# A change to a kernel

A Trainium2 kernel in raw Bass. Each change is traced through the code before it is run; then its result is given, and at the end why.

## The inputs

From the reference program:

~~~python
kernel_name = 'mk_perceiver_d1_seqx_r4_40e0aa'
~~~

The reference program's inputs, by name, type and shape:

~~~text
x: float32 [64, 32, 512]
ctx_512: float32 [64, 257, 128]
L0_xattn_Wq: float32 [2048, 512]
L0_xattn_w_kc_q: float32 [16, 128, 384]
L0_xattn_w_kc_kv: float32 [16, 128, 128]
L0_xattn_W_qr: float32 [16, 384, 64]
L0_xattn_W_kr: float32 [16, 128, 64]
L0_xattn_Wo: float32 [512, 2048]
L0_attn_basis_q: float32 [64, 512]
L0_attn_phase_q: float32 [512, 64]
L0_attn_amp_q: float32 [512, 64]
L0_attn_basis_k: float32 [64, 512]
L0_attn_phase_k: float32 [512, 64]
L0_attn_amp_k: float32 [512, 64]
L0_attn_basis_v: float32 [64, 512]
L0_attn_phase_v: float32 [512, 64]
L0_attn_amp_v: float32 [512, 64]
L0_attn_basis_o: float32 [64, 512]
L0_attn_phase_o: float32 [512, 64]
L0_attn_amp_o: float32 [512, 64]
L0_ffn_amp_w: float32 [512, 512]
L0_ffn_amp_b: float32 [512]
L0_ffn_ph_w: float32 [512, 512]
L0_ffn_ph_b: float32 [512]
L0_ffn_ent_w: float32 [2, 512, 2048]
L0_ffn_ent_b: float32 [2, 2048]
L0_ffn_ent_pw: float32 [2, 2048, 512]
L0_ffn_ent_pb: float32 [2, 512]
L0_ffn_path_w: float32 [2, 2, 512, 512]
L0_ffn_path_b: float32 [2, 2, 512]
L0_ffn_phase: float32 [2, 2, 512]
L0_ffn_ln3_g: float32 [2, 512]
L0_ffn_ln3_b: float32 [2, 512]
L0_ffn_ln4_g: float32 [2, 512]
L0_ffn_ln4_b: float32 [2, 512]
~~~

## The kernel

This version passes the check below. Parts that the changes do not touch are left out, as marked.

~~~python
from contextlib import ExitStack
import numpy as np
import concourse.bass as bass
from concourse import mybir
ALU = mybir.AluOpType
ACT = mybir.ActivationFunctionType
F32 = mybir.dt.float32
F32R = mybir.dt.float32r
AX_X = mybir.AxisListType.X
P = 128
B, S, D = 64, 32, 512
L, DC = 257, 128
H, K = 16, 128
DQ, R = 384, 64
HARM, HD = 64, 32
FE = 2048
TILES = B * S // P
BT = P // S
# ... lines 19 to 21 left out
HG = 4
EPS = 1e-5
PI = float(np.pi)
def wait(engine, sem, value):
    if isinstance(value, int) and value <= 0:
        return
    engine.wait_ge(sem, value)
# ... lines 29 to 41 left out
def low_part(nc, low, value, high):
    return nc.vector.tensor_tensor(low, value, high.bitcast(F32), ALU.subtract)
def query_path(nc, x_s, early, w_qr, w_kr, late, angle_q, centre_q, x1, spare, crossing, ident, eps, w_vo_dram, q_dram):
    with ExitStack() as ctx:
# ... lines 46 to 48 left out
        def sem(name):
            handle = ctx.enter_context(nc.semaphore(name))
            used.append(handle.num)
            return handle
# ... lines 53 to 215 left out
        def _(dve):
# ... lines 217 to 237 left out
            def rotate(i, J, k):
# ... lines 239 to 245 left out
                nc.vector.tensor_tensor(rot[:, k % 2], weight, angles, ALU.mult).then_inc(rot_ready, 1)
            def split_rot(n, k):
                dve.wait_ge(rot_rounded, n + 1)
                wait(dve, multiplied, n - 1)
                low_part(nc, rot_parts[1][:, k % 2], rot[:, k % 2], rot_parts[0][:, k % 2]).then_inc(rot_split, 1)
# ... lines 251 to 256 left out
            def split_vo(i, J):
                dve.wait_ge(vo_rounded, 2 * i + J + 1)
                low_part(nc, w_vo[1][:, J], ps[:, VO_BANK], w_vo[0][:, J]).then_inc(vo_split, 1)
# ... lines 260 to 318 left out
        def _(pe):
# ... lines 320 to 362 left out
            def carry(i, J, sign):
# ... lines 364 to 368 left out
                if first(i) and J == 1 and sign == 0:
                    pe.wait_ge(x_split, TILES)
# ... lines 371 to 417 left out
        def _(act):
            def normalise_group(g):
                act.wait_ge(x_measured, 4 * g + 4)
                nc.scalar.activation(deviation[:], moments[:, :, 1], ACT.Sqrt, bias=eps[:]).then_inc(x_rooted, 1)
# ... lines 422 to 425 left out
            def round_x(t):
                act.wait_ge(x_turned, t + 1)
                nc.scalar.activation(x_place(x_t[0], t), flipped(t), ACT.Copy).then_inc(x_rounded, 1)
            def round_keys(i, e):
                act.wait_ge(key_ready, 4 * i + e + 1)
                wait(act, multiplied, 8 * i + e - 3)
                nc.scalar.activation(key_parts[0][:, e], turned_raw[:, e % 2], ACT.Copy).then_inc(key_rounded, 1)
            def round_wq(i, ab):
                act.wait_ge(early_loaded[ab], 16 * (i + 1))
                wait(act, projected, 8 * i - 1 + ab)
                nc.scalar.activation(wq_parts[0][:, ab], raw_early[:, ab, 0:D].rearrange("p (c k) -> p c k", c=CD), ACT.Copy).then_inc(wq_rounded, 1)
            def round_rot(n, k):
                act.wait_ge(rot_ready, n + 1)
                wait(act, multiplied, n - 1)
                nc.scalar.activation(rot_parts[0][:, k % 2], rot[:, k % 2], ACT.Copy).then_inc(rot_rounded, 1)
            def copy_p(U, ab):
                act.wait_ge(multiplied, 4 * U + 2 * ab + 1)
                wait(act, m_stored, 4 * (U - 1) + 2 * ab + 2)
                nc.scalar.activation(p_sb[:, ab], ps[:, P_BANK], ACT.Copy).then_inc(p_copied, 1)
            def store_a(U, ab, sign):
                act.wait_ge(projected, 4 * U + 2 * sign + ab + 1)
                wait(act, reduced, 4 * (U - 1) + 2 * sign + 2)
                nc.scalar.activation(q_sb[:, ab, sign], ps[:, A_BANK + ab], ACT.Copy).then_inc(a_stored, 1)
            def store_qr(U, sign):
                act.wait_ge(reduced, 4 * U + 2 * sign + 2)
                wait(act, carried, 4 * (U - 1) + 2 * sign + 2)
                nc.scalar.activation(qr_sb[:, sign].rearrange("p b s -> p s b"), ps[:, QR_BANK].rearrange("p (s b) -> p s b", s=G),
                                     ACT.Copy).then_inc(qr_stored, 1)
            def store_qc(U, J, sign):
                base = BASES[J][sign]
                for ab in range(2):
# ... lines 457 to 460 left out
                    nc.scalar.activation(staged[:, :, ab, base:base + G], ps[:, QC_BANK + ab].rearrange("p (b s) -> p b s", b=B),
                                         ACT.Copy).then_inc(qc_stored, 1)
            def store_vo(i, J):
                act.wait_ge(vo_done, 2 * i + J + 1)
                wait(act, w_vo_out[J], 32 * i)
                nc.scalar.activation(w_vo[0][:, J], ps[:, VO_BANK], ACT.Copy).then_inc(vo_rounded, 1)
# ... lines 467 to 522 left out
            act.dma_start(angle[:], angle_q).then_inc(angle_loaded, 16)
            act.dma_start(raw_qr[:, 0].rearrange("p c r -> p (c r)"), w_qr[0]).then_inc(qr_loaded[0], 16)
            act.dma_start(centre[:], centre_q).then_inc(centre_loaded, 16)
            act.dma_start(raw_early[:, 0], early[0]).then_inc(early_loaded[0], 16)
# ... lines 527 to 546 left out
HOLO = CD * 3 * HARM + D
class HoloWeights:
    def __init__(self, spare, amp_nat, phase_nat, basis_o, amp_o, phase_o):
        self.amp_nat, self.phase_nat, self.basis_o, self.amp_o, self.phase_o = amp_nat, phase_nat, basis_o, amp_o, phase_o
# ... lines 551 to 553 left out
    def load(self, sp, loaded):
        nat = HOLO - D
        sp.dma_start(self.phase[:, 0:nat], self.phase_nat.rearrange("p t i -> p (t i)")).then_inc(loaded, 16)
        sp.dma_start(self.phase[:, nat:], self.phase_o).then_inc(loaded, 16)
        sp.dma_start(self.amp[:, 0:nat], self.amp_nat.rearrange("p t i -> p (t i)")).then_inc(loaded, 16)
        sp.dma_start(self.amp[:, nat:], self.amp_o).then_inc(loaded, 16)
        sp.dma_start(self.basis_out, self.basis_o).then_inc(loaded, 16)
class Crossing:
    def __init__(self, nc, ctx, cache_t, rope_kv):
        sb = lambda n, s: ctx.enter_context(nc.sbuf_tensor(n, s, F32))
        sem = lambda n: ctx.enter_context(nc.semaphore(n))
        self.cache_t, self.rope_kv = cache_t, rope_kv
# ... lines 566 to 579 left out
    def load(self, sp, b, u):
        at = bass.ds(b, 1)
        sp.dma_start(self.raw[u], self.cache_t[at].rearrange("b d l -> d (b l)")).then_inc(self.raw_loaded[u], 16)
        half = DC // 2
        for lo, hi in ((0, half), (half, 0)):
            sp.dma_start(self.swapped[u][lo:lo + half], self.cache_t[at, hi:hi + half].rearrange("b d l -> d (b l)")).then_inc(self.raw_loaded[u], 16)
    def first_queries(self, sp, q_dram):
        for u in range(2):
            sp.dma_start(self.q[:, u, 0:(H - 2) * S], q_dram[u, :, 0:H - 2].rearrange("d h s -> d (h s)")).then_inc(self.q_loaded[u], 16)
    W_VO_GROUPS = [0, H // 2, H - 2, H]
    def output_weights(self, sp, w_vo_dram, k):
        at = slice(self.W_VO_GROUPS[k], self.W_VO_GROUPS[k + 1])
        for part in range(2):
            sp.dma_start(self.w_vo[part][:, at].bitcast(F32), w_vo_dram[part][:, at]).then_inc(self.w_vo_loaded[k], 16)
    def rotate_first(self, nc, pool, part):
        pool.wait_ge(self.table_loaded, 16)
        pool.wait_ge(self.raw_loaded[0], 48)
        nc.gpsimd.tensor_tensor(part[:, 0], self.raw[0], self.table[:, 0], ALU.mult).then_inc(self.pool_chained, 1)
        nc.gpsimd.tensor_tensor(part[:, 1], self.swapped[0], self.table[:, 1], ALU.mult).then_inc(self.pool_chained, 1)
        pool.wait_ge(self.pool_chained, 2)
        nc.gpsimd.tensor_tensor(self.keys[:], part[:, 0], part[:, 1], ALU.add).then_inc(self.rotated, 1)
    def first(self, sp):
# ... lines 602 to 608 stand in the diff
        sem = lambda n: ctx.enter_context(nc.semaphore(n))
        CH = H // HG
        STEPS = 2 * BT
        PAIRS = 2 * B
        END = L - 1
        raw_later, swapped_later = sb("c_raw_later", [P, BT - 2, L]), sb("c_swapped_later", [P, BT - 2, L])
        crossing.raw += [raw_later[:, u] for u in range(BT - 2)]
        crossing.swapped += [swapped_later[:, u] for u in range(BT - 2)]
        table, raw, swapped = crossing.table, crossing.raw, crossing.swapped
        table_loaded, raw_loaded = crossing.table_loaded, crossing.raw_loaded
        part = sb("c_part", [P, 2, L])
# ... lines 620 to 625 stand in the diff
        total = sb("c_total", [P, 2, 2])
        inverse = sb("c_inverse", [P, 2, 2])
        e = sb("c_e", [P, 2, 2, L])
        e_t = pair("c_e_t", [P, 2, 2, H * S])
        ends = sb("c_ends", [P, 2, CH])
        ends_spread = sb("c_ends_spread", [P, 2, P * CH])
        whole = sb("c_whole", [P, 2, H * S])
        mixed = pair("c_mixed", [P, 2, H, BT, S])
        w_vo, w_vo_loaded = crossing.w_vo, crossing.w_vo_loaded
        scratch = sb("c_scratch", [P, D])
        row_sum, neg_mean, squares = (sb(f"c_{n}", [P, 1]) for n in ("row_sum", "neg_mean", "squares"))
        sc_ps = ctx.enter_context(nc.psum_tensor("c_sc_ps", [P, 4, D], F32))
# ... lines 638 to 647 stand in the diff
        ends_stored, ends_back = ([sem(f"c_{n}{v}") for v in range(2)] for n in ("ends_stored", "ends_back"))
        mix_done, mix_taken, mix_rounded, mix_split = (sem(f"c_{n}") for n in ("mix_done", "mix_taken", "mix_rounded", "mix_split"))
        warmed, rooted, inverted = sem("c_warmed"), sem("c_rooted"), sem("c_inverted")
        holo_loaded, holo_stepped, holo_cosined, holo_weighed = (sem(f"c_holo_{n}") for n in ("loaded", "stepped", "cosined", "weighed"))
        out_done, out_free, centred, squared, kept = (sem(f"c_{n}") for n in ("out_done", "out_free", "centred", "squared", "kept"))
        block = ctx.enter_context(nc.Block())
        q_in = q_dram.rearrange("b d h s -> b d (h s)")
        x_tiles = x.rearrange("(t p) d -> t p d", p=P)
        staged = x1[:, TILES // 2:].rearrange("p t d -> p (t d)").rearrange("p (b x) -> p b x", b=B)
# ... lines 657 to 666 left out
        def known(i, least):
            return not isinstance(i, int) or i >= least
        @block.sync
        def _(sp):
            def spread_ends(i, u):
                b, v = BT * i + u, u % 2
                at = bass.ds(b, 1)
                wait(sp, mix_taken, b - 1)
                sp.wait_ge(ended, 2 * b + 2)
# ... lines 676 to 684 stand in the diff
                    if isinstance(b, int) and b < 2:
                        continue
                    wait(sp, scored, 2 * (b - BT) + 2)
                    sp.dma_start(q[u][:, 0:(H - 2) * S], q_in[bass.ds(b, 1), :, 0:(H - 2) * S].rearrange("b d x -> d (b x)")).then_inc(q_loaded[u], 16)
                    sp.dma_start(q[u][:, (H - 2) * S:], staged[:, bass.ds(b, 1)].rearrange("p b x -> p (b x)")).then_inc(q_loaded[u], 16)
                    if known(i, 1):
                        spread_ends(i - 1, u)
                if isinstance(i, int) and i == TILES - 1:
                    for u in range(BT):
# ... lines 694 to 704 stand in the diff
        def _(pool):
            pool.sem_clear(left_counted)
            pool.wait_ge(table_loaded, 16)
            def rotate(b, u, tile_of_b):
                pool.wait_ge(raw_loaded[u], 48 * (tile_of_b + 1))
                nc.gpsimd.tensor_tensor(part[:, 0], raw[u], table[:, 0], ALU.mult).then_inc(pool_chained, 1)
# ... lines 711 to 720 stand in the diff
                if half == 0:
                    wait(pool, ends_stored[v], 32 * i + 16 * (u // 2))
                nc.gpsimd.tensor_tensor(ends[:, v, 2 * half:2 * half + 2], e[:, half, :, END], inverse[:, half], ALU.mult).then_inc(ended, 1)
            def split_mixed(b, u, w):
                pool.wait_ge(mix_rounded, b + 1)
# ... lines 726 to 731 stand in the diff
                    b = BT * i + u
# ... lines 733 to 738 stand in the diff
            split_mixed(B - 1, BT - 1, 1)
        @block.vector
        def _(dve):
            def find_peak(n, v):
                dve.wait_ge(scored, n + 1)
                wait(dve, exped, n - 1)
                nc.vector.tensor_reduce(peak[:, v], sc_ps[:, 2 * v:2 * v + 2, 0:L], AX_X, ALU.max, negate=True).then_inc(peaked, 1)
            def normalise(n, v):
# ... lines 747 to 749 left out
                dve.wait_ge(dve_chained, n + 1)
                nc.vector.tensor_tensor(e[:, v, :, 0:END], e[:, v, :, 0:END], inverse[:, v].unsqueeze(2).to_broadcast([P, 2, END]), ALU.mult).then_inc(normed, 1)
            def split_turned(n, u, half):
                dve.wait_ge(et_rounded, n + 1)
                at = slice(2 * P * half, 2 * P * (half + 1))
# ... lines 755 to 761 stand in the diff
                dve.wait_ge(ends_back[v], 32 * i + 16 * (u // 2) + 16)
                wait(dve, mix_split, b - 1)
                spread = ends_spread[:, v].rearrange("p (x c) -> p c x", c=CH)
                by_chunk = lambda a: a.rearrange("p (c x) -> p c x", c=CH)
                nc.vector.scalar_tensor_tensor(by_chunk(whole[:, v]), spread, kv_t[u][:, END:L], by_chunk(mix_ps[:]),
                                               ALU.mult, ALU.add).then_inc(mix_taken, 1)
            def add_out(t):
# ... lines 769 to 772 left out
                nc.vector.scalar_tensor_tensor(row, out_ps[:], 1.0, row, ALU.mult, ALU.add, accum_out=row_sum[:]).then_inc(out_free, 1)
                dve.wait_ge(out_free, t + 1)
                nc.vector.tensor_scalar(neg_mean[:], row_sum[:], -1.0 / D, None, ALU.mult).then_inc(centred, 1)
            def keep_moments(t):
                dve.wait_ge(squared, t + 1)
                nc.vector.tensor_copy(stat[:, 0, bass.ds(t, 1)], neg_mean[:])
                nc.vector.tensor_copy(stat[:, 1, bass.ds(t, 1)], squares[:]).then_inc(kept, 1)
            def tile(i, w):
                for j in range(STEPS):
                    n, u, half = STEPS * i + j, j // 2, j % 2
                    b = BT * i + u
                    more = not (isinstance(n, int) and n == PAIRS - 1)
                    if more:
                        find_peak(n + 1, 1 - half)
                    if half == 1 and (u or known(i, 1)):
                        add_end(i - (u == 0), (u - 1) % BT)
# ... lines 789 to 802 stand in the diff
            phase, nat = holo.phase, HOLO - D
            parts = [(phase[:, 0:nat], crossing.q[:].rearrange("p u x -> p (u x)")[:, 0:nat]), (phase[:, nat:], q_later[:, 0])]
            for angle, turns in parts:
                nc.vector.tensor_scalar(turns, angle, 1.0 / (2 * PI), MAGIC, ALU.mult, ALU.add).then_inc(holo_stepped, 1)
            dve.wait_ge(holo_stepped, 2)
            for angle, turns in parts:
                nc.vector.tensor_scalar(turns, turns, MAGIC, None, ALU.subtract).then_inc(holo_stepped, 1)
            for n, turn in enumerate((TURN_HI, TURN_LO)):
                dve.wait_ge(holo_stepped, 2 * n + 4)
                for angle, turns in parts:
                    nc.vector.scalar_tensor_tensor(angle, turns, -turn, angle, ALU.mult, ALU.add).then_inc(holo_stepped, 1)
            add_end(TILES - 1, BT - 1)
            dve.wait_ge(rooted, 1)
            nc.vector.reciprocal(stat[:, 1, 0:TILES - 2], stat[:, 1, 0:TILES - 2]).then_inc(inverted, 1)
# ... lines 817 to 819 left out
            nc.vector.tensor_tensor(holo.amp, holo.amp, holo.phase, ALU.mult).then_inc(holo_weighed, 1)
# ... lines 821 to 825 left out
        def _(act):
            def exponential(n, v):
# ... lines 828 to 830 left out
                for c in range(2):
                    last = nc.scalar.activation(e[:, v, c], sc_ps[:, 2 * v + c, 0:L], ACT.Exp, bias=peak[:, v, c:c + 1],
                                                accum_out=total[:, v, c:c + 1])
                last.then_inc(exped, 1)
            def round_turned(n, b, u, half):
                act.wait_ge(turned, n + 1)
                if half == 0:
                    wait(act, mix_done, b - 1)
# ... lines 839 to 847 stand in the diff
                    wait(act, out_done, t - 1)
                nc.scalar.activation(mixed[0][:, w, :, u], whole[:, u % 2].rearrange("p (h s) -> p h s", h=H), ACT.Copy).then_inc(mix_rounded, 1)
            def square_row(t):
                act.wait_ge(centred, t + 1)
                row = x1[:, bass.ds(t, 1)].rearrange("p t d -> p (t d)")
                if isinstance(t, int) and t == 0:
                    act.wait_ge(warmed, 1)
                nc.scalar.activation(scratch[:], row, ACT.Square, bias=neg_mean[:], accum_out=squares[:]).then_inc(squared, 1)
            def tile(i, w):
                for j in range(STEPS):
                    n, u, half = STEPS * i + j, j // 2, j % 2
                    b = BT * i + u
# ... lines 860 to 873 stand in the diff
            nc.scalar.activation(holo.phase, holo.phase, ACT.Abs).then_inc(holo_cosined, 1)
            act.wait_ge(holo_cosined, 1)
            nc.scalar.activation(holo.phase, holo.phase, ACT.Sin, bias=half_pi[:], scale=-1.0).then_inc(holo_cosined, 1)
            act.wait_ge(kept, TILES - 2)
            nc.scalar.activation(stat[:, 1, 0:TILES - 2], stat[:, 1, 0:TILES - 2], ACT.Sqrt, bias=eps[:], scale=1.0 / D).then_inc(rooted, 1)
            for t in (TILES - 2, TILES - 1):
                square_row(t)
        @block.tensor
        def _(pe):
            def score(n, b, t, u, half):
                if half == 0:
                    pe.wait_ge(q_loaded[u], queries_in(u, t))
                    pe.wait_ge(rotated_, b + 1)
                wait(pe, exped, n - 1)
                for c in range(2):
                    at = slice((2 * half + c) * P, (2 * half + c + 1) * P)
                    last = nc.tensor.matmul(sc_ps[:, 2 * half + c, 0:L], q[u][:, at], kv_t[u], start=True, stop=True)
                last.then_inc(scored, 1)
            def turn_weights(n, half):
                pe.wait_ge(normed, n + 1)
                wait(pe, et_split, n)
                for c in range(2):
# ... lines 896 to 907 stand in the diff
                wait(pe, mix_taken, b)
                for k in range(2):
                    last = multiply_parts(nc, mix_ps[:], [a[:, u, k] for a in kv], [a[:, u % 2, k] for a in e_t], k == 0, k == 1)
                last.then_inc(mix_done, 1)
            def project(t, w, heads):
# ... lines 913 to 915 left out
                for h in heads:
                    if h in crossing.W_VO_GROUPS:
                        pe.wait_ge(w_vo_loaded[crossing.W_VO_GROUPS.index(h)], 32)
# ... lines 919 to 924 left out
            def tile(i, w):
                for j in range(STEPS):
                    n, u, half = STEPS * i + j, j // 2, j % 2
                    b = BT * i + u
                    if not (isinstance(n, int) and n == PAIRS - 1):
                        ahead = (j + 1) % STEPS
# ... lines 931 to 938 stand in the diff
                        project(i - 2, w, shares[j])
                    if half == 0 and (u or known(i, 1)):
                        mix(b - 1, (u - 1) % BT)
            score(0, 0, 0, 0, 0)
            in_tiles(pe, tile)
            mix(B - 1, BT - 1)
            project(TILES - 2, 0, range(11, H))
            project(TILES - 1, 1, range(H))
# ... lines 947 to 949 left out
def self_attention(nc, x1, stat, holo, basis_t, bias, ident, eps, loads):
    with ExitStack() as ctx:
        sb = lambda n, s: ctx.enter_context(nc.sbuf_tensor(n, s, F32))
        sem = lambda n: ctx.enter_context(nc.semaphore(n))
# ... lines 954 to 1004 left out
        def _(sp):
            sp.dma_start(basis[:], basis_t).then_inc(basis_loaded, 16)
            loads.first(sp)
        @block.gpsimd
        def _(pool):
            def body(i):
                for v in range(2):
# ... lines 1012 to 1017 left out
                    nc.gpsimd.tensor_tensor(xn[:, v], row_of(t), stat[:, 0, bass.ds(t, 1)].to_broadcast([P, D]), ALU.add).then_inc(fetched, 1)
                    pool.wait_ge(fetched, t + 1)
                    nc.gpsimd.tensor_tensor(xn[:, v], xn[:, v], stat[:, 1, bass.ds(t, 1)].to_broadcast([P, D]), ALU.mult).then_inc(normed, 1)
            repeat(pool, TURNS, body)
        @block.tensor
        def _(pe):
# ... lines 1024 to 1068 left out
            def mix(t):
                for done in (e_out_a, e_out_d, z_out_a, z_out_d):
                    pe.wait_ge(done, t + 1)
                for h in range(HH):
                    half = h % 2
# ... lines 1074 to 1116 left out
        def _(dve):
# ... lines 1118 to 1125 left out
            def weigh(t, v):
                dve.wait_ge(exped, t + 1)
                nc.vector.tensor_reduce(total[:, v], e[:, v], AX_X, ALU.add).then_inc(summed, 1)
# ... lines 1129 to 1131 left out
                nc.vector.tensor_tensor(e[:, v], e[:, v], inverse[:, v].unsqueeze(2).to_broadcast([P, HH, S]), ALU.mult).then_inc(weighed, 1)
# ... lines 1133 to 1151 left out
            def add(t):
# ... lines 1153 to 1156 left out
                nc.vector.tensor_scalar(neg_mean[:], row_sum[:], -1.0 / D, None, ALU.mult).then_inc(centred, 1)
            def keep(t):
                dve.wait_ge(squared, t + 1)
                nc.vector.tensor_copy(stat[:, 0, bass.ds(t, 1)], neg_mean[:])
                nc.vector.tensor_copy(stat[:, 1, bass.ds(t, 1)], squares[:]).then_inc(kept, 1)
            dve.sem_inc(kept, 1)
            dve.wait_ge(rooted_last, 1)
            nc.vector.reciprocal(stat[:, 1, TILES - 2:], stat[:, 1, TILES - 2:]).then_inc(inverted_last, 1)
            dve.wait_ge(weights_done, 2)
            nc.vector.tensor_scalar(score_w[:].rearrange("p (t r) j -> p r t j", r=4),
                                    ps[0:HARM, 2:6, 0:4 * HARM].rearrange("p r (t j) -> p r t j", t=4),
                                    float(np.float32(1.0) / np.sqrt(np.float32(HD))), None, ALU.mult).then_inc(score_w_out, 1)
# ... lines 1169 to 1173 left out
        def _(act):
            def take_input(t):
                act.wait_ge(turned, t + 1)
                wait(act, reduced_done, t)
                nc.scalar.activation(xn_t[:], ps[:, T_BANK].rearrange("p (c x) -> p c x", c=CD), ACT.Copy).then_inc(turned_out, 1)
# ... lines 1179 to 1190 left out
            def step(t, v, new=True, mid=True, old=True, ahead=True):
                if new:
                    act.wait_ge(u_done, 2 * t + 1)
                    wait(act, scored, t)
                    nc.scalar.activation(u_sb[:, 0], ps[:, U_BANK].rearrange("p (k b s) -> p b k s", k=HG, b=BT), ACT.Copy).then_inc(u_out_a, 1)
# ... lines 1196 to 1207 left out
                if mid:
                    act.wait_ge(ro_done, 2 * t)
                    wait(act, out_done, t - 1)
                    nc.scalar.activation(ro_sb, ps[:, P_BANK, 0:P], ACT.Copy).then_inc(ro_out, 1)
                if new:
                    act.wait_ge(z_done, 2 * t + 2)
                    wait(act, ro_done, 2 * t)
                    nc.scalar.activation(z_sb[:, 8:16].rearrange("p h j -> p (h j)"), ps[:, Z_BANK + 1], ACT.Copy).then_inc(z_out_a, 1)
                if ahead:
                    take_reduced(t + 1, 1 - v)
            nc.scalar.activation(stat[:, 1, TILES - 2:], stat[:, 1, TILES - 2:], ACT.Sqrt, bias=eps[:], scale=1.0 / D).then_inc(rooted_last, 1)
            act.wait_ge(weights_done, 2)
            places = value_w[HARM:2 * HARM].rearrange("p (c cp k kp) j -> p c cp k kp j", c=2, cp=2, k=2)
            for r in range(4):
                for c in range(2):
                    nc.scalar.activation(places[:, c, r % 2, :, r // 2],
                                         ps[HARM:2 * HARM, VALUE_BANKS[r], c * 2 * HARM:(c + 1) * 2 * HARM].rearrange("p (k j) -> p k j", k=2),
                                         ACT.Copy).then_inc(value_w_out, 1)
# ... lines 1226 to 1232 left out
class FoldLoads:
    def __init__(self, nc, ctx, paths, ent_in, ent_out, path, columns):
        sb = lambda n, s: ctx.enter_context(nc.sbuf_tensor(n, s, F32))
        sem = lambda n: ctx.enter_context(nc.semaphore(n))
# ... lines 1237 to 1253 left out
def fold_weights(nc, loads, path, rows, x2, stat, eps, spare, half_pi, folded, bias, out_norm, ident, gate):
    PH = LAYERS + LAYERS * PW
    with ExitStack() as ctx:
        sb = lambda n, s: ctx.enter_context(nc.sbuf_tensor(n, s, F32))
        sem = lambda n: ctx.enter_context(nc.semaphore(n))
# ... lines 1259 to 1370 left out
        def _(dve):
# ... lines 1372 to 1376 left out
            def sum_entangled(l, ks):
                for k in ks:
# ... lines 1379 to 1383 left out
                    nc.vector.scalar_tensor_tensor(sum_, right[:, slot], at, sum_, ALU.mult, ALU.add).then_inc(accumulated, 1)
                    dve.wait_ge(accumulated, l * CF + k + 1)
            def split_matrix(j, n, m):
                dve.wait_ge(rounded, CD * n + m + 1)
                low_part(nc, folded[1][:, j, m], raw[:, j % 2, m], folded[0][:, j, m]).then_inc(split, 1)
            def finish(j, n):
                matrix = raw[:, j % 2]
                for m in range(CD):
# ... lines 1392 to 1399 left out
                    nc.vector.tensor_scalar(matrix[:, m], matrix[:, m], col[:, GAIN + j * CD + m:GAIN + j * CD + m + 1], None, ALU.mult).then_inc(gained, 1)
# ... lines 1401 to 1407 left out
            nc.vector.reciprocal(stat[:, 1], stat[:, 1]).then_inc(inverted, 1)
# ... lines 1409 to 1419 left out
            nc.vector.tensor_scalar(phases[:], phases[:], float(np.sqrt(2.0)), None, ALU.mult).then_inc(modulated, 1)
            dve.wait_ge(modulated, 1)
            for l in range(LAYERS):
                for p in range(PW):
                    at = slice(32 * p, 32 * p + 1)
                    nc.vector.tensor_tensor(acc[at, 2 * l + 1], acc[at, 2 * l + 1], phases[at, l * PW + p], ALU.mult).then_inc(rows_weighed, 1)
# ... lines 1426 to 1436 left out
class GateWeights:
    def __init__(self, nc, ctx, paths, gate_w, gate_b):
# ... lines 1439 to 1442 left out
        self.loaded, self.fetched, self.normed = (ctx.enter_context(nc.semaphore(f"e_{n}")) for n in ("loaded", "fetched", "normed"))
# ... lines 1444 to 1447 left out
    def normalise_first(self, nc, pool, x2, stat):
        for u in range(4):
            nc.gpsimd.tensor_tensor(self.tiles[:, u], x2[:, u], stat[:, 0, u:u + 1].to_broadcast([P, D]), ALU.add).then_inc(self.fetched, 1)
            pool.wait_ge(self.fetched, u + 1)
            nc.gpsimd.tensor_tensor(self.tiles[:, u], self.tiles[:, u], stat[:, 1, u:u + 1].to_broadcast([P, D]), ALU.mult).then_inc(self.normed, 1)
        pool.wait_ge(self.normed, 4)
def feed_forward(nc, x2, stat, gate, spare, folded, bias, out_norm, eps, half_pi, ident, out):
    with ExitStack() as ctx:
        sb = lambda n, s, dtype=F32: ctx.enter_context(nc.sbuf_tensor(n, s, dtype))
        pair = lambda n, s: [sb(f"{n}_{part}", s, F32R) for part in ("high", "low")]
        sem = lambda n: ctx.enter_context(nc.semaphore(n))
        G, STEPS = 4, 4
        UNITS, TURNS = G * STEPS, TILES // G
        T = G * P
# ... lines 1462 to 1494 left out
        def _(sp):
            def body(i, final=False):
# ... lines 1497 to 1502 left out
                sp.dma_start(out.rearrange("(i u p) d -> i p u d", u=G, p=P)[bass.ds(i, 1)].rearrange("i p u d -> p (i u) d"),
                             x2[:, bass.ds(G * i, G)]).then_inc(stored, 16)
# ... lines 1505 to 1507 left out
        def _(pool):
            nc.gpsimd.memset(minus_quarter[:], -PI / 4).then_inc(preset, 1)
            def normalise_tiles(i):
                for u in range(G):
                    t = G * i + u
                    wait(pool, x_turned, t - G + 1)
                    nc.gpsimd.tensor_tensor(xn[:, u], row_of(t), stat[:, 0, bass.ds(t, 1)].to_broadcast([P, D]), ALU.add).then_inc(fetched, 1)
                    pool.wait_ge(fetched, t + 1)
                    nc.gpsimd.tensor_tensor(xn[:, u], xn[:, u], stat[:, 1, bass.ds(t, 1)].to_broadcast([P, D]), ALU.mult).then_inc(normed, 1)
            def shift_rows(i):
                for u in range(G):
                    t = G * i + u
                    pool.wait_ge(fetched, t + 1)
                    nc.gpsimd.tensor_tensor(row_of(t), row_of(t), out_norm[:, 1], ALU.add).then_inc(shifted, 1)
            def body(i, final=False):
# ... lines 1523 to 1525 left out
                for u in range(G - final):
                    pool.wait_ge(y_normed, UNITS * i + MM + u + 1)
                    nc.gpsimd.tensor_tensor(y[:, u], y[:, u], out_norm[:, 0], ALU.mult).then_inc(gained, 1)
# ... lines 1529 to 1599 left out
        def _(act):
            def round_weights(which, f, raw):
                nc.scalar.activation(tile_of(weights[0][:, which], f), tile_of(raw, f), ACT.Copy).then_inc(weights_rounded, 1)
            def round_input(i, u):
# ... lines 1604 to 1606 left out
                nc.scalar.activation(tile_of(xn_t[0], u), input_ps[:, u % 2].rearrange("p (c x) -> p c x", c=CD), ACT.Copy).then_inc(x_turned_out, 1)
            def make_gates(i):
# ... lines 1609 to 1616 left out
                nc.scalar.activation(angle[:], angle[:], ACT.Sin, bias=half_pi[:], scale=-1.0).then_inc(sined, 1)
# ... lines 1618 to 1620 left out
            def round_gated(i, u):
# ... lines 1622 to 1624 left out
                nc.scalar.activation(tile_of(h_t[0], u), tile_of(angle, u), ACT.Copy).then_inc(h_rounded, 1)
            def store_turned(i, q):
# ... lines 1627 to 1629 left out
                nc.scalar.activation(tile_of(h_t[0], u), turn_ps[:, q % 2].rearrange("p (c x) -> p c x", c=CD), ACT.Copy).then_inc(y_out, 1)
            def square(i, q):
# ... lines 1632 to 1636 left out
                nc.scalar.activation(deviation[:, u:u + 1], squares[:, u:u + 1], ACT.Sqrt, bias=eps[:], scale=1.0 / D).then_inc(rooted, 1)
# ... lines 1638 to 1664 left out
        def _(dve):
            def split_weights(which, f, raw):
                dve.wait_ge(weights_rounded, CD * which + f + 1)
                low_part(nc, tile_of(weights[1][:, which], f), tile_of(raw, f), tile_of(weights[0][:, which], f)).then_inc(weights_split, 1)
            def split_input(i, u):
                dve.wait_ge(x_turned_out, G * i + u + 1)
                low_part(nc, tile_of(xn_t[1], u), input_ps[:, u % 2].rearrange("p (c x) -> p c x", c=CD), tile_of(xn_t[0], u)).then_inc(x_split, 1)
            def apply_gates(i):
                dve.wait_ge(sined, i + 1)
                for f in range(CD):
                    dve.wait_ge(sigmad, CD * i + f + 1)
                    nc.vector.scalar_tensor_tensor(angle[:, f], angle[:, f], float(np.sqrt(2.0)), sigma[:, f], ALU.mult, ALU.mult).then_inc(h_ready, 1)
            def split_gated(i, u):
                dve.wait_ge(h_rounded, G * i + u + 1)
                low_part(nc, tile_of(h_t[1], u), tile_of(angle, u), tile_of(h_t[0], u)).then_inc(h_split, 1)
            def split_turned(i, q):
                u = q % G
                dve.wait_ge(y_out, MM * i + q + 1)
                low_part(nc, tile_of(h_t[1], u), turn_ps[:, q % 2].rearrange("p (c x) -> p c x", c=CD), tile_of(h_t[0], u)).then_inc(y_split, 1)
            def take(i, q):
# ... lines 1685 to 1691 left out
                nc.vector.scalar_tensor_tensor(y[:, u], mm_ps[:, q % 4], 1.0, bias[:, j], ALU.mult, ALU.add, accum_out=total[:, u:u + 1]).then_inc(biased, 1)
                dve.wait_ge(biased, n + 1)
                nc.vector.tensor_scalar(neg_mean[:, u:u + 1], total[:, u:u + 1], -1.0 / D, None, ALU.mult).then_inc(centred, 1)
            def normalise(i, q):
# ... lines 1696 to 1699 left out
                nc.vector.tensor_scalar(y[:, u], y[:, u], neg_mean[:, u:u + 1], rstd[:, u:u + 1], ALU.add, ALU.mult).then_inc(y_normed, 1)
            def add_row(i, u):
# ... lines 1702 to 1704 left out
                nc.vector.tensor_tensor(row_of(t), row_of(t), y[:, u], ALU.add).then_inc(summed, 1)
# ... lines 1706 to 1735 left out
                if not final:
                    split_gated(i + 1, G - 1)
                normalise(i, UNITS - 1)
            repeat_to_last(dve, TURNS, body)
            add_row(TURNS - 1, G - 2)
# ... lines 1741 to 1747 stand in the diff
    ends_dram = nc.dram_tensor("end_weights", (B, P, H // HG), F32, kind="Internal").ap()
    with ExitStack() as ctx:
        sb = lambda n, s: ctx.enter_context(nc.sbuf_tensor(n, s, F32))
        ident = sb("ident", [P, P])
        stat = sb("stat", [P, 2, TILES])
        eps = sb("eps", [P, 1])
        half_pi = sb("half_pi", [P, 1])
        ready = ctx.enter_context(nc.semaphore("ident_ready"))
        with nc.Block() as block:
            @block.gpsimd
            def _(pool):
                nc.gpsimd.memset(ident[:], 0.0).then_inc(ready, 1)
                nc.gpsimd.memset(eps[:], EPS).then_inc(ready, 1)
                nc.gpsimd.memset(half_pi[:], PI / 2).then_inc(ready, 1)
                pool.wait_ge(ready, 3)
                nc.gpsimd.affine_select(out=ident[:], in_=ident[:], compare_op=ALU.not_equal, fill=1.0,
                                        base=0, pattern=[[-1, P]], channel_multiplier=1).then_inc(ready, 1)
                pool.wait_ge(ready, 4)
        x1 = sb("x1", [P, TILES, D])
        spare = sb("spare", [P, 2 * HOLO + CD * HARM])
        holo = HoloWeights(spare, amp_nat, phase_nat, basis_o, amp_o, phase_o)
        with ExitStack() as scope:
# ... lines 1770 to 1776 stand in the diff
        gate = GateWeights(nc, ctx, paths, gate_w, gate_b)
        with ExitStack() as fold_scope:
            loads = FoldLoads(nc, fold_scope, paths, ent_in, ent_out, path, columns)
            self_attention(nc, x1, stat, holo, basis_t, bias, ident, eps, loads)
            fold_weights(nc, loads, path, rows, x1, stat, eps, spare, half_pi, folded, bias, out_norm, ident, gate)
        feed_forward(nc, x1, stat, gate, spare, folded, bias, out_norm, eps, half_pi, ident, out)
def rope_tables(length, dim):
    inv = (1.0 / 10000.0 ** (np.arange(0, dim, 2, dtype=np.float32) / np.float32(dim))).astype(np.float32)
    f = np.arange(length, dtype=np.float32)[:, None] * inv[None, :]
# ... lines 1786 to 1788 left out
def kernel(**inputs):
# ... lines 1790 to 1792 left out
    sin_k, cos_k = rope_tables(L, DC)
    swap_q = (np.arange(DQ) + DQ // 2) % DQ
    sign_q = np.where(np.arange(DQ) < DQ // 2, -1.0, 1.0)
    frequency = np.repeat((1.0 / 10000.0 ** (np.arange(0, DQ, 2, dtype=np.float32) / np.float32(DQ))).astype(np.float32), 2).astype(np.float64)
    away = frequency[:, None] * (np.arange(S // 2) + 0.5)
    middle = frequency * ((S - 1) / 2)
    by_chunk = lambda a: np.stack(a).astype(np.float32).reshape(len(a), CQ, P, -1).transpose(2, 0, 1, 3)
    angle_q = by_chunk([np.cos(away), np.sin(away)])
# ... lines 1801 to 1806 stand in the diff
    late = np.concatenate([g["xattn_w_kc_kv"], g["xattn_Wo"].T.reshape(H, K, D)], axis=2)
    by_row = lambda a: a.reshape(CD, P, -1).transpose(1, 0, 2)
    three = lambda kind: by_row(np.concatenate([g[f"attn_{kind}_{n}"] for n in "qkv"], axis=1))
    column = lambda a: a.reshape(-1, P).T
    gains = [np.ones(D, np.float32), g["ffn_ln3_g"][0], g["ffn_ln4_g"][0], g["ffn_ln3_g"][1]]
    offsets = [np.zeros(D, np.float32), g["ffn_ln3_b"][0], g["ffn_ln4_b"][0], g["ffn_ln3_b"][1]]
    columns = np.concatenate([column(a) for a in (*gains, *offsets, *g["ffn_ent_b"])], axis=1)
    rows_ = np.concatenate([g["ffn_ent_pb"], g["ffn_path_b"].reshape(-1, D), g["ffn_phase"].reshape(-1, D),
                            g["ffn_ln4_g"][1:], g["ffn_ln4_b"][1:]])
# ... lines 1816 to 1821 stand in the diff
        "basis_t": by_row(np.concatenate([g[f"attn_basis_{n}"].T for n in "qvkk"], axis=1)),
        "basis_o": by_row(g["attn_basis_o"].T), "amp_o": np.tile(g["attn_amp_o"].T, (2, 1)), "phase_o": np.tile(g["attn_phase_o"].T, (2, 1)),
        "ent_in": ent(g["ffn_ent_w"].transpose(0, 2, 1)), "ent_out": ent(g["ffn_ent_pw"]),
        "path": g["ffn_path_w"].reshape(2, 2, CD, P, D).transpose(0, 3, 1, 2, 4),
        "columns": columns, "rows": rows_,
        "gate_w": np.stack([by_row(g["ffn_ph_w"]), by_row(g["ffn_amp_w"])], axis=1),
        "gate_b": np.stack([column(g["ffn_ph_b"]), column(g["ffn_amp_b"])], axis=1),
# ... lines 1829 to 1836 left out
~~~

## The check

Each version is built for the chip and then run in the instruction-level simulator with its race detector on. The run must end, and the outputs must be finite and agree with the reference within bounds. A version can fail by a data race, a semaphore race, a deadlock, NaN or inf, wrong values, a read of memory that it has not written, or a refusal by the build. The simulator fills memory that was never written with NaN and refuses most reads of bytes that still belong to an earlier tile.

## Change 1, to the kernel above

~~~diff
--- before.py
+++ after.py
@@ -602,7 +602,7 @@
         sp.dma_start(self.table[:], self.rope_kv).then_inc(self.table_loaded, 16)
         for u in range(2):
             self.load(sp, u, u)
-def cross_attention(nc, crossing, holo, x, q_dram, w_vo_dram, ends_dram, x1, stat, ident, eps, half_pi, left_counted):
+def cross_attention(nc, crossing, holo, x, cache_n, rope_n, q_dram, w_vo_dram, ends_dram, x1, spare, stat, ident, eps, half_pi, left_counted):
     with ExitStack() as ctx:
         sb = lambda n, s, dtype=F32: ctx.enter_context(nc.sbuf_tensor(n, s, dtype))
         pair = lambda n, s: [sb(f"{n}_{part}", s, F32R) for part in ("high", "low")]
@@ -620,6 +620,8 @@
         kv_later = sb("c_kv_t", [P, BT - 1, L])
         kv_t = [crossing.keys[:]] + [kv_later[:, u] for u in range(BT - 1)]
         kv = pair("c_kv", [P, BT, 2, P])
+        own = spare[:, 0:2048].rearrange("p (n k d) -> p n k d", n=8, k=2)
+        own_table, own_raw, own_part, own_kv = own[:, 0:2], [own[:, 2 + v] for v in range(2)], own[:, 4:6], [own[:, 6 + v] for v in range(2)]
         q_later = sb("c_q", [P, BT - 2, H * S])
         q = [crossing.q[:, u] for u in range(2)] + [q_later[:, u] for u in range(BT - 2)]
         peak = sb("c_peak", [P, 2, 2])
@@ -638,10 +640,11 @@
         et_ps = ctx.enter_context(nc.psum_tensor("c_et_ps", [P, D], F32))
         mix_ps = ctx.enter_context(nc.psum_tensor("c_mix_ps", [P, D], F32))
         out_ps = ctx.enter_context(nc.psum_tensor("c_out_ps", [P, D], F32))
-        kv_ps = ctx.enter_context(nc.psum_tensor("c_kv_ps", [P, D], F32))
         x_loaded = sem("c_x_loaded")
         q_loaded, rotated_, pool_chained = crossing.q_loaded, crossing.rotated, crossing.pool_chained
-        kv_turned, kv_rounded, kv_split = (sem(f"c_{n}") for n in ("kv_turned", "kv_rounded", "kv_split"))
+        own_table_loaded, own_chained, own_ready, kv_rounded, kv_split = (
+            sem(f"c_{n}") for n in ("own_table_loaded", "own_chained", "own_ready", "kv_rounded", "kv_split"))
+        own_loaded = [sem(f"c_own_loaded{v}") for v in range(2)]
         scored, peaked, exped, normed = sem("c_scored"), sem("c_peaked"), sem("c_exped"), sem("c_normed")
         turned, et_rounded, et_split, dve_chained = sem("c_turned"), sem("c_et_rounded"), sem("c_et_split"), sem("c_dve_chained")
         ended = sem("c_ended")
@@ -676,9 +679,14 @@
                 sp.dma_start(ends_dram[at].rearrange("b p c -> p (b c)"), ends[:, v]).then_inc(ends_stored[v], 16)
                 sp.wait_ge(ends_stored[v], 32 * i + 16 * (u // 2) + 16)
                 sp.dma_start(ends_spread[:, v], ends_dram[at].rearrange("b p c -> b (p c)").to_broadcast([P, P * CH])).then_inc(ends_back[v], 16)
+            def load_own(b, u):
+                sp.dma_start(own_raw[u % 2], cache_n[bass.ds(b, 1)].rearrange("b p k d -> p (b k) d")).then_inc(own_loaded[u % 2], 16)
             def tile(i, w):
                 for u in range(BT):
                     b = BT * i + u
+                    if not (isinstance(b, int) and b < 2):
+                        wait(sp, own_chained, 2 * (b - 2) + 2)
+                        load_own(b, u)
                     if known(i, 1):
                         wait(sp, rotated_, b - BT + 1)
                         crossing.load(sp, b, u)
@@ -694,11 +702,16 @@
                         sp.wait_ge(q_loaded[u], queries_in(u, i))
                 sp.dma_start(x1[:, bass.ds(i, 1)].rearrange("p t d -> p (t d)"),
                              x_tiles[bass.ds(i, 1)].rearrange("t p d -> p (t d)")).then_inc(x_loaded, 16)
+            sp.dma_start(own_table, rope_n).then_inc(own_table_loaded, 16)
+            for u in range(2):
+                load_own(u, u)
             for u in range(2, BT):
                 crossing.load(sp, u, u)
             in_tiles(sp, tile)
+            spread_ends(TILES - 1, 0)
+            sp.wait_ge(kv_split, B)
             holo.load(sp, holo_loaded)
-            for u in range(BT):
+            for u in range(1, BT):
                 spread_ends(TILES - 1, u)
             sp.wait_ge(x_loaded, 16 * TILES)
         @block.gpsimd
@@ -711,10 +724,20 @@
                 nc.gpsimd.tensor_tensor(part[:, 1], swapped[u], table[:, 1], ALU.mult).then_inc(pool_chained, 1)
                 pool.wait_ge(pool_chained, 2 * b + 2)
                 wait(pool, scored, 2 * (b - BT) + 2)
-                wait(pool, kv_turned, b - BT + 1)
                 wait(pool, mix_taken, b - BT + 1)
                 nc.gpsimd.tensor_tensor(kv_t[u], part[:, 0], part[:, 1], ALU.add).then_inc(rotated_, 1)
                 pool.wait_ge(rotated_, b + 1)
+            def rotate_own(b, u, t):
+                half = DC // 2
+                pool.wait_ge(own_loaded[u % 2], 32 * t + 16 * (u // 2) + 16)
+                wait(pool, own_ready, 2 * b)
+                nc.gpsimd.tensor_tensor(own_part[:, 0], own_raw[u % 2], own_table[:, 0], ALU.mult).then_inc(own_chained, 1)
+                nc.gpsimd.tensor_tensor(own_part[:, 1], own_raw[u % 2], own_table[:, 1], ALU.mult).then_inc(own_chained, 1)
+                pool.wait_ge(own_chained, 2 * b + 2)
+                wait(pool, kv_split, b - 1)
+                for lo, hi in ((0, half), (half, 0)):
+                    nc.gpsimd.tensor_tensor(own_kv[u % 2][:, :, lo:lo + half], own_part[:, 0, :, lo:lo + half], own_part[:, 1, :, hi:hi + half],
+                                            ALU.add).then_inc(own_ready, 1)
             def keep_ends(n, i, u, half):
                 pool.wait_ge(normed, n + 1)
                 v = u % 2
@@ -726,6 +749,9 @@
                 nc.gpsimd.tensor_tensor(mixed[1][:, w, :, u], whole[:, u % 2].rearrange("p (h s) -> p h s", h=H),
                                         mixed[0][:, w, :, u].bitcast(F32), ALU.subtract).then_inc(mix_split, 1)
             rotate(1, 1, 0)
+            pool.wait_ge(own_table_loaded, 16)
+            for u in range(2):
+                rotate_own(u, u, 0)
             def tile(i, w):
                 for j in range(STEPS):
                     n, u, half = STEPS * i + j, j // 2, j % 2
@@ -733,6 +759,8 @@
                     keep_ends(n, i, u, half)
                     if half == 0 and not (isinstance(b, int) and b + 2 >= B):
                         rotate(b + 2, (u + 2) % BT, i + (u + 2) // BT)
+                    if half == 1 and not (isinstance(b, int) and b + 2 >= B):
+                        rotate_own(b + 2, (u + 2) % BT, i + (u + 2) // BT)
                     if half == 1 and (u or known(i, 1)):
                         split_mixed(b - 1, (u - 1) % BT, w if u else 1 - w)
             in_tiles(pool, tile)
@@ -755,7 +783,7 @@
                 low_part(nc, e_t[1][:, u % 2, :, at], et_ps[:].rearrange("p (k x) -> p k x", k=2), e_t[0][:, u % 2, :, at]).then_inc(et_split, 1)
             def split_kv(b, u):
                 dve.wait_ge(kv_rounded, b + 1)
-                low_part(nc, kv[1][:, u], kv_ps[:, 0:2 * P].rearrange("p (k x) -> p k x", k=2), kv[0][:, u]).then_inc(kv_split, 1)
+                low_part(nc, kv[1][:, u], own_kv[u % 2], kv[0][:, u]).then_inc(kv_split, 1)
             def add_end(i, u):
                 b, v = BT * i + u, u % 2
                 dve.wait_ge(mix_done, b + 1)
@@ -789,14 +817,15 @@
                     if more:
                         normalise(n + 1, 1 - half)
                     split_turned(n, u, half)
-                    if half == 0:
-                        split_kv(b, u)
+                    if half == 0 and not (isinstance(b, int) and b + 1 >= B):
+                        split_kv(b + 1, (u + 1) % BT)
                     if j == 2 and known(i, 2):
                         add_out(i - 2)
                     if j == 4 and known(i, 2):
                         keep_moments(i - 2)
             find_peak(0, 0)
             normalise(0, 0)
+            split_kv(0, 0)
             in_tiles(dve, tile)
             dve.wait_ge(holo_loaded, 80)
             dve.wait_ge(scored, 2 * B)
@@ -839,9 +868,9 @@
                 nc.scalar.activation(e_t[0][:, u % 2, :, 2 * P * half:2 * P * (half + 1)], et_ps[:].rearrange("p (k x) -> p k x", k=2),
                                      ACT.Copy).then_inc(et_rounded, 1)
             def round_kv(b, u):
-                act.wait_ge(kv_turned, b + 1)
+                act.wait_ge(own_ready, 2 * b + 2)
                 wait(act, mix_done, b - BT + 1)
-                nc.scalar.activation(kv[0][:, u], kv_ps[:, 0:2 * P].rearrange("p (k x) -> p k x", k=2), ACT.Copy).then_inc(kv_rounded, 1)
+                nc.scalar.activation(kv[0][:, u], own_kv[u % 2], ACT.Copy).then_inc(kv_rounded, 1)
             def round_mixed(b, u, t, w):
                 act.wait_ge(mix_taken, b + 1)
                 if u == 0:
@@ -860,14 +889,15 @@
                     if not (isinstance(n, int) and n == PAIRS - 1):
                         exponential(n + 1, 1 - half)
                     round_turned(n, b, u, half)
-                    if half == 0:
-                        round_kv(b, u)
+                    if half == 0 and not (isinstance(b, int) and b + 1 >= B):
+                        round_kv(b + 1, (u + 1) % BT)
                     if half == 1 and (u or known(i, 1)):
                         round_mixed(b - 1, (u - 1) % BT, i if u else i - 1, w if u else 1 - w)
                     if j == 3 and known(i, 2):
                         square_row(i - 2)
             nc.scalar.activation(scratch[:, 0:1], ident[:, 0:1], ACT.Exp).then_inc(warmed, 1)
             exponential(0, 0)
+            round_kv(0, 0)
             in_tiles(act, tile)
             round_mixed(B - 1, BT - 1, TILES - 1, 1)
             act.wait_ge(holo_stepped, 8)
@@ -896,12 +926,6 @@
                     for k in range(2):
                         last = nc.tensor.transpose(et_ps[:, (2 * k + c) * P:(2 * k + c + 1) * P], e[:, half, c, k * P:(k + 1) * P], ident[:])
                 last.then_inc(turned, 1)
-            def turn_kv(b, u):
-                pe.wait_ge(rotated_, b + 1)
-                wait(pe, kv_split, b)
-                for k in range(2):
-                    last = nc.tensor.transpose(kv_ps[:, k * P:(k + 1) * P], kv_t[u][:, k * P:(k + 1) * P], ident[:])
-                last.then_inc(kv_turned, 1)
             def mix(b, u):
                 pe.wait_ge(et_split, 2 * b + 2)
                 pe.wait_ge(kv_split, b + 1)
@@ -931,8 +955,6 @@
                         t = i + (j + 1) // STEPS
                         score(n + 1, BT * t + ahead // 2, t, ahead // 2, ahead % 2)
                     turn_weights(n, half)
-                    if half == 0:
-                        turn_kv(b, u)
                     if j >= 3 and known(i, 1):
                         project(i - 1, 1 - w, shares[j])
                     if j < 3 and known(i, 2):
@@ -1741,7 +1763,7 @@
             dve.wait_ge(y_normed, UNITS * TURNS)
             nc.vector.tensor_tensor(y[:, G - 1], y[:, G - 1], out_norm[:, 0], ALU.mult).then_inc(gained, 1)
             add_row(TURNS - 1, G - 1)
-def perceiver_block(nc, x, x_s, cache_t, early, w_qr, w_kr, late, angle_q, centre_q, rope_kv, amp_nat, phase_nat, basis_t, basis_o, amp_o, phase_o,
+def perceiver_block(nc, x, x_s, cache_t, cache_n, rope_n, early, w_qr, w_kr, late, angle_q, centre_q, rope_kv, amp_nat, phase_nat, basis_t, basis_o, amp_o, phase_o,
                     ent_in, ent_out, path, columns, rows, gate_w, gate_b, out):
     q_dram = nc.dram_tensor("carried_queries", (B, DC, H, S), F32, kind="Internal").ap()
     w_vo_dram = [nc.dram_tensor(f"output_weights_{part}", (P, H, D), F32, kind="Internal").ap() for part in ("high", "low")]
@@ -1770,7 +1792,7 @@
             crossing = Crossing(nc, scope, cache_t, rope_kv)
             used = query_path(nc, x_s, early, w_qr, w_kr, late, angle_q, centre_q, x1, spare, crossing, ident, eps, w_vo_dram, q_dram)
             left_counted = range(min(used), max(used) + 1)
-            cross_attention(nc, crossing, holo, x, q_dram, w_vo_dram, ends_dram, x1, stat, ident, eps, half_pi, left_counted)
+            cross_attention(nc, crossing, holo, x, cache_n, rope_n, q_dram, w_vo_dram, ends_dram, x1, spare, stat, ident, eps, half_pi, left_counted)
         folded = [ctx.enter_context(nc.sbuf_tensor(f"folded_{part}", [P, 4, CD, D], F32R)) for part in ("high", "low")]
         bias, out_norm = sb("bias", [P, 4, D]), sb("out_norm", [P, 2, D])
         paths = sb("paths", [P, PW, CD, D])
@@ -1801,6 +1823,7 @@
     centre_q = by_chunk([np.cos(middle), sign_q * np.sin(middle), -np.sin(middle), sign_q * np.cos(middle)])[..., 0]
     sign_k = np.where(np.arange(DC) < DC // 2, np.float32(-1), np.float32(1))
     rope_kv = np.stack([cos_k.T, (sin_k * sign_k).T], axis=1)
+    by_key = lambda a: a[:, :L - 1].reshape(len(a), 2, P, DC).transpose(0, 2, 1, 3)
     rows = lambda a, c: a.reshape(H, c, P, -1).transpose(0, 2, 1, 3).reshape(H, P, -1)
     keys_q = g["xattn_w_kc_q"].transpose(0, 2, 1)
     early = np.concatenate([rows(g["xattn_Wq"].reshape(H, K, D).transpose(0, 2, 1), CD), rows(keys_q, CQ), rows(keys_q[:, swap_q], CQ)], axis=2)
@@ -1816,6 +1839,7 @@
     ent = lambda a: a.reshape(2, CF, P, D).transpose(0, 2, 1, 3)
     arrays = {
         "x": g["x"].reshape(B * S, D), "x_s": g["x"].transpose(1, 0, 2).reshape(B * S, D), "cache_t": g["ctx_512"].transpose(0, 2, 1),
+        "cache_n": by_key(g["ctx_512"]), "rope_n": by_key(np.stack([cos_k, np.roll(sin_k * sign_k, DC // 2, axis=1)])).transpose(1, 0, 2, 3),
         "early": early, "w_qr": rows(g["xattn_W_qr"], CQ), "w_kr": g["xattn_W_kr"].transpose(0, 2, 1).reshape(H // 2, P, DC), "late": late,
         "angle_q": angle_q, "centre_q": centre_q, "rope_kv": rope_kv,
         "amp_nat": three("amp"), "phase_nat": three("phase"),
~~~

### Trace

1. Hunks in order.
 - Signature of `cross_attention`: gains `cache_n, rope_n, spare`.
 - Buffers: `own`, eight `[P, 2, 128]` slots in `spare[:, 0:2048]` (table 2, raw 2, part 2, kv 2).
 - `kv_ps` and `kv_turned` go. `own_table_loaded`, `own_chained`, `own_ready` and two `own_loaded` arrive.
 - SP: `load_own`, the table load, and a new order at the end around `wait_ge(kv_split, B)`.
 - Pool: the `kv_turned` wait leaves `rotate`; `rotate_own` is added in the prologue and at half 1.
 - DVE and ACT: `split_kv` and `round_kv` read `own_kv` and run one batch earlier.
 - PE: `turn_kv` is removed.
 - Host and call sites: `by_key`, `cache_n`, `rope_n`.

2. Shapes. CD = 512/128 = 4, so HOLO = 4·3·64 + 512 = 1280 and `spare` has 2·1280 + 256 = 2816 columns. 8·2·128 = 2048 fits. `own[:, 0:2]` is `[P,2,2,128]`, and `rope_n` after `.transpose(1, 0, 2, 3)` is `[P,2,2,128]`. `cache_n[bass.ds(b, 1)]` becomes `[P, 2, 128]`, equal to `own_raw[v]`. SBUF does not grow and one PSUM bank is freed. The dictionary order `x, x_s, cache_t, cache_n, rope_n, early` matches the new signature. All new operands start at partition 0. Pool touches SBUF only, which the Trainium skill's GPSIMD page requires.

3. Are the values the same? The old `turn_kv` put key k·128+p on partition p with d in the columns. `by_key` reshapes the first 256 keys to (2, P) and swaps, so key k·128+p sits at `[p, k]`. The old rotation is raw[d]·cos[d] + raw[d±64]·s[d], with s = sin·sign. The table's second plane is s rolled by 64, so part1[d] = raw[d]·s[d−64 mod 128]. The add takes part1 at `hi`: for d = 5 this is raw[69]·s[5]; for d = 70 it is raw[6]·s[(6−64) mod 128] = s[70]. Both are right. The last key (END) still comes from `kv_t[u][:, END:L]`.

4. `own_raw` and its semaphore. Loads of parity v add 16 each, two per tile. `own_loaded` is awaited at `32 * t + 16 * (u // 2) + 16`: b=0 needs 16, b=2 needs 32, b=4 needs 48, b=63 (t=15, u=3) needs 512. Parity 1 gets 32 loads, 512. Can two loads share the semaphore in flight? `wait(sp, own_chained, 2 * (b - 2) + 2)` requires both multiplies of b−2, which waited for its load. No overlap, and the reuse of the raw slot is covered too.

5. `own_part` and `own_kv`. The multiplies of b follow `wait(pool, own_ready, 2 * b)`, so both adds of b−1 have read the parts. The adds follow `own_chained >= 2b+2`. `own_kv[u % 2]` was last used by b−2; `wait(pool, kv_split, b - 1)` means splits 0..b−2 have finished, and each waited on `kv_rounded`, so ACT's read is finished as well. For b=2 the wait is 1, met by the prologue `split_kv(0, 0)`. ACT reads after `own_ready >= 2b+2`, both halves.

6. `kv` slots, four deep. `round_kv(b)` waits `mix_done >= b-3`, that is mix(b−4), the last reader of slot b%4. Running one batch earlier keeps the wait tied to its own b. DVE's low write follows `kv_rounded`. `mix(b)` waits `kv_split >= b+1`. Counts: one prologue split plus b+1 for b=0..62 gives 64 in all.

7. The removed waits. `kv_t[u]` is now read by `score` and by `add_end`. `rotate` keeps `scored >= 2(b-BT)+2` and `mix_taken >= b-BT+1`, which cover both readers. The `kv_turned` wait covered only the deleted transpose. PE's `kv_split` wait in `turn_kv` covered only `kv_ps`.

8. First trips for deadlock. SP issues the table, own 0, own 1, then raw 2 and 3. Pool does `rotate(1,1,0)`, whose load was issued by `first`, then own 0 and 1. Besides its load and its own multiplies, own 1 needs `own_ready >= 2`. ACT does `exponential(0,0)` then `round_kv(0,0)`; DVE then splits. Pool at b=0 half 1 runs `rotate_own(2)`: `own_loaded[0] >= 32` comes from SP position 2, which waits `own_chained >= 2`, met already. This closes.

9. Middle trip, b=20. Pool at half 1 runs `rotate_own(22)`, needing `kv_split >= 21`, issued by DVE at (19, half 0), and SP's position 22 load, which waits `own_chained >= 42`, from own 20, done at Pool position 18. Before it, SP position 21 does `spread_ends` of b=17, needing `ended >= 36` and `mix_taken >= 16`, both earlier. ACT's `round_kv(21)` at (20, half 0) needs `own_ready >= 44`, produced at Pool (19, half 1). That Pool step follows `keep_ends` n=39, needing `normed >= 40`, which DVE issues at n=38. `keep_ends` of b=20 half 0 needs the store of 18, from SP position 22, behind `own_chained >= 42`, already reached. No cycle.

10. Last trip. The suspicion is that SP at `wait_ge(kv_split, B)` holds back a spread that split 63 needs. Split 63 is issued at DVE (62, half 0), after `add_end` of 60 at (61, half 1), which waits on `ends_back` for 60. `spread_ends(TILES - 1, 0)` is exactly b=60 and stands before the wait; its `mix_taken >= 59` comes from `add_end(58)`. Pool must reach `rotate_own(63)` at (61, half 1): `keep_ends(61, half 0)` waits `ends_stored[1] >= 480`, thirty stores, b=1..59 odd, all issued by SP position 63. ACT (62, half 0) follows `round_mixed(60)`, again fed by spread 60. `add_end(61)` is only at (62, half 1), after split 63. The wait releases, and spreads 61 to 63 follow.

11. Does `holo.load` overwrite live bytes in `spare`? `kv_split >= 64` follows the last read of `own_kv`; the Pool reads of raw, table and parts all precede `own_ready >= 128`, on which ACT waited before rounding. All DMA writes into `own` were awaited by Pool. The load is ordered. Before the phase, `spare` is used by `query_path`, whose ending lines are left out; no cross-attention line other than `holo` used it.

12. Remaining. Four more semaphores are allocated, and `pool.sem_clear(left_counted)` clears the query path's range. The numbering and the total are not shown, so no finding rests on them. Peeled last batches use `b + 2 >= B` and `b + 1 >= B` with integer b, consistent with the existing `rotate` guard.

13. Weighing. No race, cycle or wrong value appears. The riskiest access is `holo.load` over the borrowed part of `spare`, closed by `sp.wait_ge(kv_split, B)`, with `spread_ends(TILES - 1, 0)` ahead of it preventing a deadlock. The residual risk is semaphore numbering and the tail of the query phase. The forecast is a pass.

Verdict before the run: it passes the check (chance of passing: 85 in 100).

### Result

The version passed the check. It also gave the right result on a Trainium2 chip.

## Why change 1 passed

A near version deadlocked:

~~~text
DeadlockException: Deadlock detected!
simulate(): machine quiescent with 6 timeline(s) still parked — deadlock:
  Core 0: DVE waits for SP, SP waits for DVE.
  The program has branches, so an instruction said to be still to come may never run.
  Core 0: DVE is stuck at I-4282 (EventSemaphore, just before kernel.py:793): c_ends_back0 (Sem184) is 480 and must be >= 496. SP I-2817 (DMACopy, kernel.py:681) would add 16, but comes 7 instructions after I-2808, where SP is stuck; 1 more instruction would add to it.
[cut]
~~~

From that version to this one:

~~~diff
--- before.py
+++ after.py
@@ -709,7 +709,8 @@
                 crossing.load(sp, u, u)
             in_tiles(sp, tile)
+            spread_ends(TILES - 1, 0)
             sp.wait_ge(kv_split, B)
             holo.load(sp, holo_loaded)
-            for u in range(BT):
+            for u in range(1, BT):
                 spread_ends(TILES - 1, u)
             sp.wait_ge(x_loaded, 16 * TILES)
~~~

The riskiest place is the end of SP's stream. `sp.wait_ge(kv_split, B)` lets `holo.load` overwrite the borrowed part of `spare` only after the last read of `own_kv`, but the wait must not stand ahead of anything split 63 needs.

DVE issues `split_kv(63, 3)` at batch 62, half 0. Before it, at batch 61, half 1, stands `add_end` of batch 60, which waits `32 * 15 + 16 * 0 + 16` = 496 on `c_ends_back0`. The parity-0 loads for batches 0 to 58 give 30·16 = 480. The 31st comes from `spread_ends(TILES - 1, 0)`. It now precedes the SP wait, so the chain runs through.

The near version issued it after the wait. By the code, 63 splits stood done (0 to 62) when DVE stopped. The message shows `c_ends_back0` at 480 and wanting 496, the DMA 7 instructions beyond stuck SP, and one more to add after that (batch 62). DVE waits for SP and SP for DVE.

Batch 61's `add_end` comes at batch 62, half 1, after split 63, so spreads 61 to 63 may follow the wait. The deciding rule comes from the code and message: an engine stuck at a wait does not issue its later instructions. The chip result was right for this version; the near version on a chip is not run.

The trace in hindsight. The forecast was right. Step 10 decided it: it identified batch 60's spread as the one split 63 needs, and its 480, 59 and thirty stores recount correctly. Step 11 closes the overwrite of `spare`.

Step 1's "two `own_loaded`" are the two semaphores of one list, and step 12's net four is right (five added, `kv_turned` removed).

Steps 11 and 12 rest partly on left-out lines: the end of `query_path`, the use of `spare` there, and semaphore numbering. The pass settles these doubts for the simulator, and the correct chip result gives no sign of trouble there.

To carry over. When a new wait on an engine's stream guards reuse of a buffer at the end of a pipelined loop, list which later instructions of that same engine the awaited count depends on, and check that they are issued before the wait.
